# A change to a kernel

A Trainium2 kernel in raw Bass. Each change is traced through the code before it is run; then its result is given, and at the end why.

## The inputs

From the reference program:

~~~python
kernel_name = 'mk_seq_postln_d1_jaxref_r4_3ed2c7'
~~~

The reference program's inputs, by name, type and shape:

~~~text
L0_attn_x: float32 [8, 1024, 512]
L0_attn_Wq: float32 [512, 512]
L0_attn_bq: float32 [512]
L0_attn_Wk: float32 [512, 512]
L0_attn_bk: float32 [512]
L0_attn_Wv: float32 [512, 512]
L0_attn_bv: float32 [512]
L0_attn_Wo: float32 [512, 512]
L0_attn_bo: float32 [512]
L0_ffn_gate_w: float32 [1408, 512]
L0_ffn_up_w: float32 [1408, 512]
L0_ffn_down_w: float32 [512, 1408]
L0_ffn_gate_s: float32 [1408]
L0_ffn_up_s: float32 [1408]
L0_ffn_down_s: float32 [512]
~~~

## The kernel

This version passes the check below. Parts that the changes do not touch are left out, as marked.

~~~python
from contextlib import ExitStack
import concourse.bass as bass
from concourse import mybir
ALU = mybir.AluOpType
ACT = mybir.ActivationFunctionType
AX = mybir.AxisListType
F32 = mybir.dt.float32
F32R = mybir.dt.float32r
P = 128
E = 512
H = 16
D = E // H
KE = E // P
C = 4
B4 = 4
A8 = 8
I = B4 * A8
Q32 = 32
A4 = 4
OPENING = 4
DIRECT = 2
# ... lines 22 to 27 left out
OPS = 7
EPS = 1e-5
SCALE = float(D) ** -0.5
def at_least(eng, sem, count):
    if isinstance(count, int) and count <= 0:
        return
    eng.wait_ge(sem, count)
def post_ln_layer(nc, x_cols, x_rows, rope, w_qkvo, biases, ffn_w, scales, down_s, eye, head_mask, out):
# ... lines 36 to 41 left out
    UNITS = tiles // 2
# ... lines 43 to 52 left out
    T8, ROWS = 8, 4
# ... lines 54 to 57 left out
    with ExitStack() as ctx:
        def sem(name):
            return ctx.enter_context(nc.semaphore(name))
        def sb(name, shape, dt=F32, within=ctx):
            return within.enter_context(nc.sbuf_tensor(name, shape, dt))
# ... lines 63 to 81 left out
        with ExitStack() as early:
# ... lines 83 to 94 left out
            aT_hi, aT_lo = (sb(name, [P, 2, B4, P], F32R, early) for name in ("aT_hi", "aT_lo"))
# ... lines 96 to 109 left out
            pX = sb("pX", [P, 2, C * B4, A4, H], F32, early)
# ... lines 111 to 113 left out
        x_hi, x_lo = (sb(name, [P, OPS, KH, E], F32R) for name in ("x_hi", "x_lo"))
# ... lines 115 to 123 left out
        slot12 = sb("slot12", [P, 2, OPS, HALF], F32R)
# ... lines 125 to 127 left out
        slot0 = sb("slot0", [P, OPS, HALF], F32R)
# ... lines 129 to 133 left out
        Q1, Q2, Q3, Q4, Q5, Q6, Q7 = range(7)
        QK_BANK = {Q1: BANK_X, Q6: BANK_X, Q7: BANK_X, Q4: BANK_X, Q2: BANK_Z, Q5: BANK_W, Q3: BANK_W}
        K0, K1, QQ0, QQ1 = range(4)
        S1X, S2X, S3X, S4X = range(4)
        S_OF = {Q5: S1X, Q6: S2X, Q7: S3X, Q3: S4X}
        S_ORDER = (Q6, Q7, Q5, Q3)
        S_SUMMED = {Q5: 1, Q7: 2, Q6: 3, Q3: 4}
        PLAIN = 7
        B_ORDER = (Q1, Q2, PLAIN, Q3, Q5, Q6, Q7, Q4)
        T_ORDER = (Q5, Q6, Q7, Q4)
        B_AT = {Q1: 0, Q2: 1, Q6: 2, Q7: 3, Q5: 4, Q4: 5, Q3: 6}
        WQ, WK, WV, WO = range(4)
        wk_raw, wq_raw = wqk_raw[:, 0], wqk_raw[:, 1]
        B_RAW = {Q1: wk_raw[:, 0:KH], Q2: wk_raw[:, KH:KE], Q3: wq_raw[:, KH:KE], Q5: t1_raw[:, :],
                 Q6: wk_raw[:, 0:KH], Q7: wq_raw[:, 0:KH], Q4: wk_raw[:, KH:KE], PLAIN: wq_raw[:, 0:KH]}
# ... lines 149 to 153 left out
        def split_of(m):
            return (aT_hi, aT_lo) if isinstance(m, int) and m == 1 else (a_hi, a_lo)
        def raw_of(m):
            return xc1 if isinstance(m, int) and m == 1 else xc
        def operand(q, m):
            t, h = {Q1: (0, 0), Q2: (0, 1), Q4: (1, 1)}.get(q, (None, None))
# ... lines 160 to 164 left out
        ps_a = ctx.enter_context(nc.psum_tensor("ps_a", [P, 2, E], F32))
        bank_x, bank_z, bank_y = [ps_x[0], ps_s[:, 1]], ps_x[1], ps_s[:, 0]
        acc = [ps_x[2], ps_x[3], ps_a[:, 0], ps_a[:, 1]]
# ... lines 168 to 192 left out
        av_done, ahi_done, alo_done, o_done = sem("av_done"), sem("ahi_done"), sem("alo_done"), sem("o_done")
# ... lines 194 to 224 left out
        def pieces_of(m):
            pieces = []
            for o, base, width, first in ((0, 2 * HALF, HALF, 0), (1, 4 * HALF, E, 0), (2, 4 * HALF, E, PART),
                                          (3, 3 * HALF, HALF, 0), (4, HALF, HALF, 0), (5, 0, HALF, 0)):
                col, at = m * (2 * PART if width == E else PART) + first, 0
# ... lines 230 to 243 left out
        FIRST_PIECES = [sum(len(pieces_of(k)) for k in range(m)) for m in range(OPENING + 1)]
        A22, A12, A11, S1, S2, S3, S4 = range(OPS)
# ... lines 246 to 254 stand in the diff
            return x.rearrange("p k (t r) -> p k t r", r=Q32)
        B11, B21, B12, B22 = blocks(0, 0), blocks(1, 0), blocks(0, 1), blocks(1, 1)
        T1 = B12
        OPERANDS = (B11, B21, even(t2), T1, even(t3), even(t4), B22)
        T_NEEDED = {P7: 1, P5: 2, P6: 3, P4: 4}
        def in_first(n):
            return isinstance(n, int) and n == 0
        def slot_h1(n, j):
            return 3 + j if in_first(n) and 1 <= j < 4 else j % 4 if j < 8 else j % 2
# ... lines 264 to 269 stand in the diff
            return (4, 4, 3)[j % 3] * n + j // 3 + 1
        def run(eng, super_step):
# ... lines 272 to 285 left out
        def _(sp):
# ... lines 287 to 315 left out
            def first_raw(t):
                if t == 0:
                    sp.wait_ge(x1_cols_stored, 16 * C * 4)
                    sp.wait_ge(a_lo_done, 2 * (UNITS - 1))
                    sp.wait_ge(s_lo_done, 4 * (UNITS - DIRECT))
                if t == 4:
                    sp.wait_ge(v_done, 2 * UNITS)
                sp.dma_start(raw[:, t // 4, t % 4], x1_cols[t].rearrange("f e q c -> (f e) (q c)"))\
                  .then_inc(raw_first if t < ROWS else raw_loaded, 16)
# ... lines 325 to 328 left out
                  .then_inc(slot_loaded[0], 16)
            def load_v(m):
# ... lines 331 to 337 stand in the diff
            def load_residual(m, rows=(0, 1)):
                if m == 0:
                    sp.wait_ge(b_lo_done, B_ORDER.index(Q6) + 1)
                    sp.wait_ge(w_summed, T_ORDER.index(Q4) + 1)
                for t in rows:
                    at_least(sp, y_done, 2 * (m - 1) + t + 1)
                    sp.dma_start(res[:, t], x_rows2[m, :, t]).then_inc(res_loaded[t], 16)
# ... lines 345 to 361 left out
            def load_slab(m):
                if not (isinstance(m, int) and m >= UNITS):
                    at_least(sp, f_lo_done, m)
                    for o, at, slab, off, n in (pieces_of(m) if m < OPENING else halved(pieces_of(m), PIECES)):
                        dst = f_all[:, o, at:at + n]
                        sp.dma_start(dst, ffn_w[slab, :, off:off + n])\
                          .then_inc(f_loaded, 16)
# ... lines 369 to 376 left out
                sp.wait_ge(v_biased, 2 * m + 2)
                sp.dma_start(v_out2[m], v_in[:, :]).then_inc(v_stored, 16)
# ... lines 379 to 394 stand in the diff
                if s + 2 < UNITS:
                    load_x(s + 2)
            load_slab(0)
            load_x(2)
            store_v(0)
            load_v(0)
            store_v(1)
            load_slab(1)
            load_x(3)
            store_slab(0)
            for s in range(DIRECT, UNITS):
# ... lines 406 to 412 stand in the diff
                  .then_inc(slot_loaded[i], 16)
            def load_raw(n, t):
                at_least(sp, blo_done, OPS * n)
                sp.dma_start(raw[:, t // ROWS, t % ROWS], x1_cols_supers[n, t]).then_inc(raw_loaded, 16)
            def load_rows(n, h):
                if is_last(n) and h == 1:
                    sp.wait_ge(blo_done, OPS * SUPERS)
                    sp.wait_ge(z_added[1], ROWS * n)
                elif h == 0:
                    at_least(sp, z_added[1], ROWS * n)
# ... lines 423 to 429 stand in the diff
                    if isinstance(n, int):
# ... lines 431 to 440 left out
            def others(n, j):
                now, last, next_ = super_of(n, 0), super_of(n, 1), super_of(n, -1)
                tail = isinstance(n, int) and n == SUPERS
                if isinstance(n, int) and n == 0 and j == 0:
                    load_v(UNITS - 1)
# ... lines 446 to 460 left out
            def rest_of_attention(j):
                if j == 2:
                    store_x1(UNITS - 3)
                if j == 3:
                    load_residual(UNITS - 1)
# ... lines 466 to 470 left out
                if j == 4:
                    sp.wait_ge(o_done, 2 * UNITS)
# ... lines 473 to 481 left out
            def exact(n):
                now, next_ = super_of(n, 0), super_of(n, -1)
                for j in range(NJ + 1):
                    if now is not None:
                        if j > 0 and (j + 2 < NJ or next_ is not None):
                            sp.wait_ge(p_done[P3], NJ * n + j)
                            load_slot((j - 1) % 3, j + 2 if j + 2 < NJ else (j - 1) % 3)
                    others(n, j)
            def load_low(n, j):
                at_least(sp, p_done[P3], NJ * n + j)
# ... lines 492 to 500 left out
            def general(n):
                now = super_of(n, 0)
                for j in range(NJ):
                    if now is not None:
                        load_low(n, j)
                        if isinstance(n, int) and n == 0 and j < 8:
                            if j == 5:
                                sp.wait_ge(o_done, 2 * UNITS)
# ... lines 509 to 523 left out
                others(n, NJ)
            sp.wait_ge(f_hi_stored, 2 * 16 * SLABS)
# ... lines 526 to 531 stand in the diff
                run(sp, exact)
            with sp.Else():
# ... lines 534 to 537 left out
        def _(pe):
# ... lines 539 to 550 left out
            def weights_made(q):
                pe.wait_ge(b_hi_done, B_ORDER.index(q) + 1)
                pe.wait_ge(b_lo_done, B_ORDER.index(q) + 1)
# ... lines 554 to 564 left out
            def block_of_qk(q, m, ahead=None):
                t = {Q1: 0, Q2: 0, Q4: 1}.get(q)
                if t is not None:
                    inputs_of_tile(m, t)
                else:
                    pe.wait_ge(s_hi_done, 4 * (m - DIRECT) + S_ORDER.index(q) + 1)
                    pe.wait_ge(s_lo_done, 4 * (m - DIRECT) + S_ORDER.index(q) + 1)
                first = isinstance(m, int) and m == DIRECT
                if first:
                    weights_made(q)
                if q == Q1:
                    if first:
                        pe.wait_ge(q0_made, DIRECT)
                    else:
                        pe.wait_ge(k1_made, m)
                elif q == Q2:
                    if first:
                        pe.wait_ge(q1_made, DIRECT)
                    else:
                        pe.wait_ge(k0_made, m)
                    at_least(pe, y_done, 2 * (m - 3) + 1)
                elif q == Q6:
                    pe.wait_ge(qk_s1_made, m - DIRECT + 1)
                elif q == Q7:
                    pe.wait_ge(qk_u2_made, m - DIRECT + 1)
                elif q == Q4:
                    pe.wait_ge(qk_u3_made, m - DIRECT + 1)
                elif q == Q5:
                    pe.wait_ge(v_biased, 2 * m + 1)
                    pe.wait_ge(q0_made, m)
                else:
                    pe.wait_ge(q1_made, m + 1)
                hi, lo = operand(q, m)
                w_hi, w_lo = weights_of(q)
                for k in range(KH):
                    last = three(ps_x[QK_BANK[q]][:, :], hi[:, k], lo[:, k], w_hi[:, k], w_lo[:, k],
                                 k == 0 and q in (Q1, Q2, Q5), k == KH - 1, ahead if k == KH - 1 else None)
                last.then_inc(qk_done[q], 1)
            def project_v(m, t, ahead=None):
                inputs_of_tile(m, t)
                bank = BANK_Y if t else BANK_W
                if isinstance(m, int) and m == 1:
                    bank = BANK_Z if t else BANK_X
                    pe.wait_ge(k1_made if t else k0_made, 1)
                elif isinstance(m, int) and m == DIRECT:
                    pe.wait_ge(k1_made if t else k0_made, 2)
                elif not isinstance(m, int) or m > DIRECT:
                    pe.wait_ge(v_biased, 2 * (m - 1) + t + 1)
                    if t == 0:
                        pe.wait_ge(q0_made, m)
                    else:
                        pe.wait_ge(y_done, 2 * (m - 3) + 2)
                hi, lo = split_of(m)
                for k in range(KE):
                    if isinstance(m, int) and m == 0:
                        pe.wait_ge(wv_hi_done, k + 1)
                        pe.wait_ge(wv_lo_done, k + 1)
                    last = three(ps_x[bank][:, :], hi[:, t, k], lo[:, t, k], wv_hi[:, k], wv_lo[:, k],
                                 k == 0, k == KE - 1, ahead if k == KE - 1 else None)
                last.then_inc(v_done, 1)
            def project_heads(m, t):
                ending = isinstance(m, int) and m >= UNITS - 2
# ... lines 627 to 634 stand in the diff
                elif t == 0:
                    pe.wait_ge(k0_made, m + 3)
# ... lines 637 to 641 left out
                for k in range(KE):
                    last = three(ps_x[bank][:, :], aT_hi[:, t, k], aT_lo[:, t, k], wo_hi[:, k], wo_lo[:, k],
                                 k == 0, k == KE - 1)
                last.then_inc(o_done, 1)
            def inputs_of_av(m):
                pe.wait_ge(spread_done, m + 1)
                pe.wait_ge(v8_loaded, 16 * (m + 1))
                at_least(pe, ahi_done, 2 * m)
                at_least(pe, alo_done, 2 * m)
            def inputs_of_score(m):
# ... lines 652 to 659 stand in the diff
                                rows = slice(64 * r, 64 * r + 64)
                                cols = slice(256 * t + 64 * b, 256 * t + 64 * b + 64)
                                last = pe.matmul(ps_a[32 * c:32 * c + 32, r, cols]
                                                 .rearrange("p (h j) -> p j h", j=A4),
                                                 v8[rows, t, B4 * c + b], pX[rows, c // 2, 4 * b + 2 * (c % 2) + t],
                                                 start=True, stop=True, skip_group_check=True)
                last.then_inc(av_done, 1)
            def score(m, parts=range(B4)):
                for b in parts:
                    for x in range(2):
                        for g in range(A8 // 2):
                            for r in range(2):
                                rows = slice(64 * r, 64 * r + 64)
                                i = A8 * b + 2 * g + x
                                last = pe.matmul(ps_s[32 * g:32 * g + 32, r]
                                                 .rearrange("p (b c t x k) -> p b x t c k", b=B4, c=2, t=2, x=2)[:, b, x],
                                                 qT[rows, :, :, i].rearrange("p t h -> p (t h)"), kX[rows, :, i],
                                                 start=True, stop=True, skip_group_check=True)
                if B4 - 1 in parts:
                    last.then_inc(scores_done, 1)
            def step(u):
                block_of_qk(Q1, u)
                if isinstance(u, int) and u == DIRECT:
                    block_of_qk(Q2, u, lambda: inputs_of_av(u - 2))
                    weigh_values(u - 2)
                    project_v(u, 0, lambda: inputs_of_score(u - 1))
                    score(u - 1)
                else:
                    block_of_qk(Q2, u, lambda: (inputs_of_av(u - 2), inputs_of_score(u - 1)))
                    weigh_values(u - 2)
                    score(u - 1)
                    project_v(u, 0)
                block_of_qk(Q6, u)
                project_v(u, 1)
                block_of_qk(Q7, u)
                project_heads(u - 2, 0)
                block_of_qk(Q4, u)
                block_of_qk(Q5, u)
                project_heads(u - 2, 1)
# ... lines 699 to 718 stand in the diff
            plain_product(0, 0, K_HALVES, BANK_X)
            plain_product(0, 1, K_HALVES, BANK_Z)
# ... lines 721 to 724 left out
            project_v(1, 0, lambda: inputs_of_score(0))
            score(0, (0, 1))
            project_v(1, 1)
            score(0, (2, 3))
# ... lines 729 to 736 left out
            step(DIRECT)
            with pe.Fori(DIRECT + 1, UNITS - 1) as i:
# ... lines 739 to 750 stand in the diff
                    slot = slots[0] if with_lo else slots[j % 3]
                    out = (bank_x[j % 2], bank_z, bank_x[j % 2], bank_y, bank_x[j % 2], bank_x[j % 2], bank_y)[i]
                    if i == P1:
# ... lines 754 to 758 left out
                    if isinstance(n, int) and n == 0 and j == 0 and i == P5:
# ... lines 760 to 763 left out
                    if i == P1:
# ... lines 765 to 768 left out
                    elif i == P2:
# ... lines 770 to 775 left out
                    elif i == P5:
# ... lines 777 to 780 left out
                    elif i == P6:
                        pe.wait_ge(s1_done, c + 1)
                    elif i == P7:
                        pe.wait_ge(u2_done, c + 1)
                    elif i == P4:
# ... lines 786 to 788 left out
                    for k in range(KH):
                        cols = slice(k * P, k * P + P)
                        start, stop = i in (P1, P2, P5) and k == 0, k == KH - 1
# ... lines 792 to 799 left out
                def down(out, h, j, r, first, last):
                    rows = slice(r * P, r * P + P)
                    pe.matmul(out[:, :], h_hi[h][:, rows], wd[:, j], start=first, stop=False, skip_group_check=True)
# ... lines 803 to 807 left out
                def down1(n, j):
                    pe.wait_ge(h1hi_done, NJ * n + j + 1)
                    pe.wait_ge(h1lo_done, NJ * n + j + 1)
                    if isinstance(n, int) and n == 0:
                        pe.wait_ge(dn_loaded[j], 16)
                        if j == 0:
                            pe.wait_ge(y_done, 2 * UNITS)
                            pe.wait_ge(alo_done, 2 * UNITS)
# ... lines 816 to 845 left out
                def super_step(n):
# ... lines 847 to 851 left out
                    first = isinstance(n, int) and n == 0
                    for j in range(NJ):
                        downs = DOWN_LATE.get(j, ()) if first and j < 8 else (j - 2,) if j > 1 else ()
                        if with_lo:
                            if first and j == 4:
                                project_heads(UNITS - 1, 0)
                                project_heads(UNITS - 1, 1)
                            if first and j < 8:
                                for k in downs:
                                    down1(n, k)
                            for i in (P1, P2, P5, P6, P7, P4, P3):
                                if first and j == 3 and i == P4:
                                    inputs_of_av(UNITS - 1)
                                    weigh_values(UNITS - 1)
                                product(n, j, i)
                            if not (first and j < 8):
# ... lines 868 to 874 stand in the diff
                            product(n, j, P7)
                        else:
                            product(n, j, P1)
                            product(n, j, P2)
                            if first and j == 4:
                                project_heads(UNITS - 1, 0)
                                project_heads(UNITS - 1, 1)
                            product(n, j - 1, P4)
                            product(n, j - 1, P3)
                            if first and j == 3:
                                inputs_of_av(UNITS - 1)
                                weigh_values(UNITS - 1)
                            product(n, j, P6)
                            for k in downs:
                                down1(n, k)
                            product(n, j, P5)
                            product(n, j, P7)
                    down1(n, NJ - 2)
                    if not with_lo:
                        product(n, NJ - 1, P4)
                        product(n, NJ - 1, P3)
# ... lines 896 to 918 left out
        def _(act):
            def high_of_wv(k):
                act.wait_ge(wv_loaded[k], 16)
                act.activation(wv_hi[:, k], wvo_raw[:, k], ACT.Copy).then_inc(wv_hi_done, 1)
            def high_of_wo(k):
                act.wait_ge(wv_loaded[k], 2 * 16)
                act.activation(wo_hi[:, k], wvo_raw[:, k], ACT.Copy).then_inc(wo_hi_done, 1)
            def high_of_block(q):
                if q in T_ORDER:
                    act.wait_ge(w_summed, T_ORDER.index(q) + 1)
                else:
                    act.wait_ge({Q1: wk_loaded[0], Q2: wk_loaded[1], PLAIN: wq_loaded[0], Q3: wq_loaded[1]}[q], 16 * KH)
                act.activation(weights_of(q)[0], B_RAW[q], ACT.Copy).then_inc(b_hi_done, 1)
            def high_of_tile(m, t):
# ... lines 933 to 944 left out
                act.activation(split_of(m)[0][:, t].rearrange("p (h k) c -> p h k c", h=2),
                               raw_of(m)[:, 2 * t:2 * t + 2], ACT.Copy).then_inc(a_hi_done, 1)
            def high_of_sum(m, q):
# ... lines 948 to 952 left out
                act.activation(s_hi[:, S_OF[q]], x_sum[:, S_OF[q]], ACT.Copy).then_inc(s_hi_done, 1)
            def spread_k(m, t):
# ... lines 955 to 958 left out
                for c in range(C):
                    last = act.activation(kX[32 * c:32 * c + 32, t, :, c % 2], kT[32 * c:32 * c + 32], ACT.Copy)
# ... lines 961 to 966 left out
            def high_of_slab(m):
                act.wait_ge(f_summed, 4 * m + 4)
                at_least(act, f_hi_stored, 2 * 16 * m)
# ... lines 970 to 980 stand in the diff
            def normalise_x1(m):
                act.wait_ge(shift_done, m + 1)
                at_least(act, x1_stored, 16 * m)
                at_least(act, x1_turned, 2 * m)
                for t in range(2):
                    act.activation(x1_out[:, t], y[:, t], ACT.Identity, bias=shift[:, t:t + 1],
                                   scale=rstd[:, t:t + 1]).then_inc(x1_done, 1)
            def spread_p(m, parts=range(A4)):
                if isinstance(m, int) and m == 0:
# ... lines 990 to 996 stand in the diff
                                          ACT.Copy, scale=own4[:, j:j + 1])
                if A4 - 1 in parts:
                    last.then_inc(spread_done, 1)
            def high_of_x(n, i):
                if isinstance(n, int) and n == 0:
                    act.wait_ge(raw_first, 16 * ROWS)
                    if i not in (P1, P2):
                        act.wait_ge(raw_loaded, 16 * ROWS)
                    act.wait_ge(qk_done[X_OVER[i]], UNITS - DIRECT)
                else:
                    act.wait_ge(raw_loaded, 16 * (T8 * n + ROWS))
                if i in T_NEEDED:
                    act.wait_ge(t_done, 4 * n + T_NEEDED[i])
                at_least(act, p_done[i], NJ * n)
                act.activation(even(x_hi[:, i]), OPERANDS[i], ACT.Copy).then_inc(bhi_done, 1)
            def step(u):
# ... lines 1013 to 1016 left out
                high_of_heads(u - 2)
# ... lines 1018 to 1022 left out
                high_of_sum(u + 1, Q6)
                if not second:
                    normalise_x1(u - 3)
                high_of_slab(u)
                high_of_sum(u + 1, Q7)
                spread_p(u - 1)
                high_of_tile(u + 1, 1)
                high_of_sum(u + 1, Q5)
                spread_k(u, 1)
# ... lines 1032 to 1049 stand in the diff
            for k in range(1, KE):
                high_of_wv(k)
            high_of_block(Q1)
            high_of_block(Q2)
# ... lines 1054 to 1059 left out
            high_of_block(Q6)
# ... lines 1061 to 1063 left out
            high_of_block(Q7)
            high_of_block(Q4)
            high_of_slab(0)
# ... lines 1067 to 1071 left out
            spread_p(0)
            spread_k(1, 1)
            high_of_sum(2, Q6)
            high_of_sum(2, Q7)
            high_of_sum(2, Q5)
            high_of_slab(1)
# ... lines 1078 to 1082 left out
            def copy_s1(n, j):
                c = NJ * n + j
                act.wait_ge(p_done[P1], c + 1)
                at_least(act, hid1_done, c if j == 0 else c - 1)
                act.activation(sg1[:, j % 2], bank_x[j % 2][:, :], ACT.Copy).then_inc(s1_done, 1)
            def copy_u3(n, j):
                c = NJ * n + j
                act.wait_ge(p_done[P7], c + 1)
# ... lines 1091 to 1093 left out
                act.activation(hid2[:, j], bank_x[j % 2][:, :], ACT.Copy).then_inc(u3_done, 1)
# ... lines 1095 to 1098 left out
            def high_of_hid1(n, j):
# ... lines 1100 to 1104 left out
                if in_first(n):
                    if 1 <= j < 4:
                        act.wait_ge(blo_done, OPS)
                    if j == 5:
                        act.wait_ge(pT_done, 2 * UNITS)
# ... lines 1110 to 1116 stand in the diff
                act.activation(sg2[:, :], sg2[:, :], ACT.Silu, scale=gu_scale[:, 0, j:j + 1]).then_inc(silu2_done, 1)
            def copy_u2(n, j):
                act.wait_ge(p_done[P6], NJ * n + j + 1)
                at_least(act, c12_done, NJ * n + j)
                act.activation(u2[:, :], bank_x[j % 2][:, :], ACT.Copy).then_inc(u2_done, 1)
            def high_of_hid2(n, j):
# ... lines 1123 to 1129 left out
                act.activation(h_hi[slot_h2(j)][:, :], hid2[:, j], ACT.Copy).then_inc(h2hi_done, 1)
# ... lines 1131 to 1137 left out
            def super_step(n):
# ... lines 1139 to 1142 left out
                    act.dma_start(out_supers[last, 1, 2], z[:, 1, 2]).then_inc(out_stored[1], 16)
                    return
# ... lines 1145 to 1150 stand in the diff
                for j in range(NJ + 1):
                    if j > 0:
                        copy_u3(n, j - 1)
                    if first and j == 0:
# ... lines 1155 to 1158 left out
                        high_of_x(0, P4)
                        high_of_x(0, P3)
                        silu_of_c11(0, 0)
                        continue
                    if j < NJ:
                        copy_s1(n, j)
                        if first and j == 2:
                            copy_u2(n, j)
                        if first and j == 3:
                            spread_p(UNITS - 1, (2, 3))
# ... lines 1169 to 1172 left out
                    if j < NJ and not (first and j == 2):
                        copy_u2(n, j)
                    if first and j == 2:
                        spread_p(UNITS - 1, (0, 1))
                    if first and j == 3:
                        high_of_heads(UNITS - 1)
                    if first and j in (1, 3, 7):
                        normalise_x1({1: UNITS - 3, 3: UNITS - 2, 7: UNITS - 1}[j])
# ... lines 1181 to 1186 left out
                for j in range(2, NJ):
                    high_of_hid2(n, j)
                    if next_ is not None and j > 3:
                        high_of_x(next_, X_ORDER[j - 4])
# ... lines 1191 to 1194 left out
        def _(pool):
            def low_of_tile(m, t):
                pool.wait_ge(a_hi_done, 2 * m + t + 1)
                hi, lo = (a[:, t].rearrange("p (h k) c -> p h k c", h=2) for a in split_of(m))
                pool.tensor_tensor(lo, raw_of(m)[:, 2 * t:2 * t + 2], hi.bitcast(F32), ALU.subtract).then_inc(a_lo_done, 1)
            def sums_of_tiles(m):
# ... lines 1201 to 1205 left out
                pool.tensor_tensor(s3, a11, a21, ALU.subtract).then_inc(x_summed, 1)
                pool.wait_ge(x_summed, 4 * (m - DIRECT) + 1)
                pool.tensor_tensor(s2, s1, a11, ALU.subtract).then_inc(x_summed, 1)
                pool.wait_ge(x_summed, 4 * (m - DIRECT) + 3)
                pool.tensor_tensor(s4, a12, s2, ALU.subtract).then_inc(x_summed, 1)
            def low_of_sum(m, q):
                pool.wait_ge(s_hi_done, 4 * (m - DIRECT) + S_ORDER.index(q) + 1)
                i = S_OF[q]
                pool.tensor_tensor(s_lo[:, i], x_sum[:, i], s_hi[:, i].bitcast(F32), ALU.subtract).then_inc(s_lo_done, 1)
            def sum_of_weights(q):
# ... lines 1216 to 1219 left out
                elif q == Q6:
                    pool.wait_ge(wq_loaded[1], 16 * KH)
                    pool.wait_ge(w_summed, T_ORDER.index(Q5) + 1)
                    pool.wait_ge(b_lo_done, B_ORDER.index(Q1) + 1)
                    a, b = B_RAW[Q3], B_RAW[Q5]
                elif q == Q7:
                    pool.wait_ge(w_summed, T_ORDER.index(Q5) + 1)
                    pool.wait_ge(b_lo_done, B_ORDER.index(PLAIN) + 1)
                    a, b = B_RAW[Q3], B_RAW[PLAIN]
                else:
                    pool.wait_ge(w_summed, T_ORDER.index(Q6) + 1)
                    pool.wait_ge(b_lo_done, B_ORDER.index(Q2) + 1)
                    a, b = B_RAW[Q2], B_RAW[Q6]
                pool.tensor_tensor(B_RAW[q], a, b, ALU.subtract).then_inc(w_summed, 1)
# ... lines 1234 to 1238 left out
            def low_of_wo(k):
                pool.wait_ge(wo_hi_done, k + 1)
                pool.tensor_tensor(wo_lo[:, k], wvo_raw[:, k], wo_hi[:, k].bitcast(F32), ALU.subtract)\
# ... lines 1242 to 1254 left out
            def low_of_slab(m):
# ... lines 1256 to 1258 left out
                pool.tensor_tensor(f_lo[:, :, :], f_all[:, 1:10], f_hi[:, :, :].bitcast(F32), ALU.subtract)\
                    .then_inc(f_lo_done, 1)
            def sums_of_slab(m):
# ... lines 1262 to 1270 left out
                pool.tensor_tensor(s3, a11, a21, ALU.subtract).then_inc(f_summed, 1)
                pool.wait_ge(f_summed, 4 * m + 1)
                pool.tensor_tensor(s2, s1, a11, ALU.subtract).then_inc(f_summed, 1)
                pool.wait_ge(f_summed, 4 * m + 3)
                pool.tensor_tensor(s4, a12, s2, ALU.subtract).then_inc(f_summed, 1)
            def step(u):
# ... lines 1277 to 1284 left out
                if not ending:
                    low_of_tile(u + 1, 0)
                    low_of_sum(u + 1, Q6)
# ... lines 1288 to 1317 left out
            def first_sums_of_x():
# ... lines 1319 to 1321 left out
                pool.tensor_tensor(even(t3), B22, B12, ALU.subtract).then_inc(t_done, 1)
                pool.wait_ge(t_done, 1)
                pool.tensor_tensor(T1, B12, B11, ALU.subtract).then_inc(t_done, 1)
                pool.wait_ge(t_done, 2)
                pool.wait_ge(qk_done[Q4], UNITS - DIRECT)
                pool.tensor_tensor(even(t2), B22, T1, ALU.subtract).then_inc(t_done, 1)
            first_sums_of_x()
            for m in range(UNITS - 3, UNITS):
                rstd_of(m)
                if m == UNITS - 3:
                    pool.wait_ge(blo_done, OPS)
# ... lines 1333 to 1364 left out
        def _(dve):
            def low_of_wv(k):
                dve.wait_ge(wv_hi_done, k + 1)
                dve.tensor_tensor(wv_lo[:, k], wvo_raw[:, k], wv_hi[:, k].bitcast(F32), ALU.subtract)\
                   .then_inc(wv_lo_done, 1)
            def low_of_first_tile(t):
                dve.wait_ge(a_hi_done, t + 1)
                hi, lo = (a[:, t].rearrange("p (h k) c -> p h k c", h=2) for a in (a_hi, a_lo))
                dve.tensor_tensor(lo, xc[:, 2 * t:2 * t + 2], hi.bitcast(F32), ALU.subtract).then_inc(a_lo_first, 1)
            def low_of_block(q):
                dve.wait_ge(b_hi_done, B_ORDER.index(q) + 1)
                hi, lo = weights_of(q)
                dve.tensor_tensor(lo, B_RAW[q], hi.bitcast(F32), ALU.subtract).then_inc(b_lo_done, 1)
# ... lines 1378 to 1395 left out
            def second_sum_of_qk(m):
                dve.wait_ge(qk_done[Q6], m - DIRECT + 1)
                at_least(dve, turned[0], 2 * m)
                dve.tensor_tensor(qk_in[:, QQ0], ps_x[BANK_X][:, :], bias[:, WQ], ALU.add).then_inc(qk_u2_made, 1)
            def third_sum_of_qk(m):
                dve.wait_ge(qk_done[Q7], m - DIRECT + 1)
                at_least(dve, turned[0], 2 * m)
                dve.tensor_tensor(qk_in[:, QQ1], ps_x[BANK_X][:, :], bias[:, WQ], ALU.add).then_inc(qk_u3_made, 1)
            def k_of_first(m):
                dve.wait_ge(qk_done[Q2], m - DIRECT + 1)
# ... lines 1406 to 1419 left out
            def add_v_bias(m, t):
# ... lines 1421 to 1424 left out
                first = isinstance(m, int) and m == 1
                bank = ((BANK_X, BANK_Z) if first else (BANK_W, BANK_Y))[t]
# ... lines 1427 to 1439 left out
            def subtract_top(m):
# ... lines 1441 to 1445 left out
                dve.tensor_tensor(prob[:, :], scores, top[:, :].unsqueeze(2).to_broadcast([P, 2 * Q32, H]),
                                  ALU.subtract).then_inc(sub_done, 1)
# ... lines 1448 to 1454 left out
            def scale_prob(m):
                dve.wait_ge(over_done, m + 1)
                dve.tensor_tensor(prob[:, :], prob[:, :], over[:, :].unsqueeze(2).to_broadcast([P, 2 * Q32, H]),
                                  ALU.mult).then_inc(prob_done, 1)
# ... lines 1459 to 1466 left out
            def low_of_heads(m):
                at_least(dve, o_done, 2 * m)
                for r in range(2):
                    dve.wait_ge(ahi_done, 2 * m + r + 1)
                    part = [a[:, :, :, :].rearrange("p t b (g r j) -> p r (t b g) j", r=2, j=A4)[:, r]
# ... lines 1472 to 1477 stand in the diff
                dve.scalar_tensor_tensor(out=shift[:, :], in0=mean_var[:, :, 0], scalar=-1.0, in1=rstd[:, :],
                                         op0=ALU.mult, op1=ALU.mult).then_inc(shift_done, 1)
            def turn_x1(m):
                at_least(dve, x1_cols_stored, 16 * C * m)
                for t in range(2):
                    dve.wait_ge(x1_done, 2 * m + t + 1)
                    dve.transpose(x1_turn[:, t].rearrange("p f k r -> p k f r"),
                                  x1_out[:, t].rearrange("p (k f e) -> p k f e", k=KE, f=KE))\
                       .then_inc(x1_turned, 1)
            def add_residual(m, rows=(0, 1)):
                ending = isinstance(m, int) and m >= UNITS - 2
                banks = (BANK_Y, BANK_W) if ending else (BANK_Z, BANK_Y)
                for t in rows:
                    dve.wait_ge(o_done, 2 * m + t + 1)
# ... lines 1492 to 1503 left out
            def low_of_x(n, i):
                dve.wait_ge(bhi_done, at_of_x(n, i))
                dve.tensor_tensor(even(x_lo[:, i]), OPERANDS[i], even(x_hi[:, i]).bitcast(F32), ALU.subtract)\
                   .then_inc(blo_done, 1)
# ... lines 1508 to 1510 left out
            def rest_of_step(u):
# ... lines 1512 to 1517 left out
                low_of_heads(u - 2)
                subtract_top(u - 1)
                if later:
                    shift_of(u - 3)
                add_v_bias(u, 0)
                second_sum_of_qk(u)
                sums_of_prob(u - 1)
                scale_prob(u - 1)
                add_v_bias(u, 1)
                third_sum_of_qk(u)
                turn_prob(u - 1)
                if later:
                    turn_x1(u - 3)
# ... lines 1531 to 1539 left out
            def last_step(u):
                begin_step(u)
                first_sum_of_qk(u)
# ... lines 1543 to 1564 stand in the diff
                turn_q(u, 0)
            low_of_wv(0)
# ... lines 1567 to 1571 left out
            low_of_block(Q2)
# ... lines 1573 to 1585 left out
            low_of_block(Q6)
            add_v_bias(1, 0)
            dve.wait_ge(late_loaded, 16 * 3)
            dve.tensor_reduce(own4[:, :], ident[:, :].rearrange("p (r j k) -> p j r k", r=2, j=A4), AX.XY,
                              ALU.max).then_inc(own_made, 1)
            subtract_top(0)
            low_of_block(Q7)
# ... lines 1593 to 1596 left out
            scale_prob(0)
# ... lines 1598 to 1610 left out
            def sum_c22(n, j):
                c = NJ * n + j
                dve.wait_ge(p_done[P5], c + 1)
                dve.wait_ge(u3_done, c + 1)
                dve.tensor_tensor(hid2[:, j], bank_y[:, :], hid2[:, j], ALU.add).then_inc(c22_done, 1)
            def sum_c11(n, j):
                c = NJ * n + j
                dve.wait_ge(p_done[P2], c + 1)
                dve.wait_ge(s1_done, c + 1)
                dve.tensor_tensor(sg1[:, j % 2], bank_z[:, :], sg1[:, j % 2], ALU.add).then_inc(c11_done, 1)
            def hidden1(n, j):
                c = NJ * n + j
                dve.wait_ge(p_done[P4], c + 1)
# ... lines 1624 to 1629 left out
            def sum_c12(n, j):
                c = NJ * n + j
                dve.wait_ge(p_done[P3], c + 1)
# ... lines 1633 to 1635 left out
            def low_of_hid1(n, j):
                dve.wait_ge(h1hi_done, NJ * n + j + 1)
                dve.tensor_tensor(h_lo[slot_h1(n, j)][:, :], hid1[:, :], h_hi[slot_h1(n, j)][:, :].bitcast(F32), ALU.subtract)\
# ... lines 1639 to 1647 left out
            def low_of_hid2(n, j):
                dve.wait_ge(h2hi_done, NJ * n + j + 1)
                dve.tensor_tensor(h_lo[slot_h2(j)][:, :], hid2[:, j], h_hi[slot_h2(j)][:, :].bitcast(F32), ALU.subtract)\
                   .then_inc(h2lo_done, 1)
            def sum_t(n, w):
                if isinstance(n, int) and n == 0:
                    dve.wait_ge(raw_first, 16 * ROWS)
                dve.wait_ge(raw_loaded, 16 * (T8 * n + ROWS))
# ... lines 1656 to 1659 left out
                dve.tensor_tensor(out, a, b, ALU.subtract).then_inc(t_done, 1)
# ... lines 1661 to 1740 left out
            def beside_sums(j):
                if j == 2:
                    scale_prob(UNITS - 1)
# ... lines 1744 to 1750 left out
            def rest_of_attention(j):
                if j == 0:
                    low_of_x(0, P4)
                    low_of_x(0, P3)
                    shift_of(UNITS - 3)
# ... lines 1756 to 1759 left out
                if j == 3:
                    low_of_heads(UNITS - 1)
                    turn_x1(UNITS - 3)
                    shift_of(UNITS - 2)
                if j == 4:
                    add_residual(UNITS - 1, (0,))
                if j == 5:
                    shift_of(UNITS - 1)
                    turn_x1(UNITS - 2)
                if j == 8:
                    turn_x1(UNITS - 1)
            def super_step(n):
# ... lines 1772 to 1781 left out
                    normalise_row(last, 3)
                    return
# ... lines 1784 to 1798 stand in the diff
                    if j > 0:
                        sum_c22(n, j - 1)
                    if first:
# ... lines 1802 to 1806 left out
                    if j > 0:
                        hidden1(n, j - 1)
                        if not (first and j == 2):
                            sum_c12(n, j - 1)
                        if first and j == 2:
# ... lines 1812 to 1814 left out
                    if first:
# ... lines 1816 to 1818 left out
                for j in range(2, NJ):
                    low_of_hid2(n, j)
                    if next_ is not None and j > 3:
                        low_of_x(next_, X_ORDER[j - 4])
# ... lines 1823 to 1843 left out
def kernel(**inputs):
# ... lines 1845 to 1849 left out
    NB, S, _ = x.shape
    TB = S // P
    con = np.ascontiguousarray
    by_tile = x.reshape(NB, TB, A8, B4, C, E).transpose(0, 1, 4, 3, 2, 5).reshape(NB * TB, P, E)
# ... lines 1854 to 1867 left out
    arrays = {
        "x_cols": con(by_tile.reshape(NB * TB, P, KE, P).transpose(0, 3, 2, 1)),
# ... lines 1870 to 1886 left out
~~~

## The check

Each version is built for the chip and then run in the instruction-level simulator with its race detector on. The run must end, and the outputs must be finite and agree with the reference within bounds. A version can fail by a data race, a semaphore race, a deadlock, NaN or inf, wrong values, a read of memory that it has not written, or a refusal by the build. The simulator fills memory that was never written with NaN and refuses most reads of bytes that still belong to an earlier tile.

## Change 1, to the kernel above

~~~diff
--- before.py
+++ after.py
@@ -246,9 +246,10 @@
         P1, P2, P6, P5, P7, P4, P3 = range(OPS)
         WEIGHTS = (A11, A12, S2, S1, S3, A22, S4)
         X_ORDER = (P1, P2, P5, P6, P7, P4, P3)
+        X_FIRST = (P1, P2, P6, P5, P7, P4, P3)
         X_OVER = (Q1, Q2, Q6, Q7, Q5, Q4, Q3)
         def at_of_x(n, i):
-            return OPS * n + X_ORDER.index(i) + 1
+            return OPS * n + (X_FIRST if isinstance(n, int) and n == 0 else X_ORDER).index(i) + 1
         def blocks(half, rows):
             return raw[:, rows].rearrange("p t (q k r) -> p k (t q) r", k=KE, r=Q32)[:, half * KH:half * KH + KH]
         def even(x):
@@ -264,6 +265,8 @@
         def last_of_slot(n, j):
             return max((k for k in range(j) if slot_h1(n, k) == slot_h1(n, j)), default=None)
         DOWN_LATE = {5: (0, 1), 6: (2, 3), 7: (4, 5)}
+        def weighed(m):
+            return m + 2 if isinstance(m, int) and m >= UNITS - 2 else m + 1
         def slot_h2(j):
             return (2, 3, 1, 0)[j % 4]
         def in_slot(n, j):
@@ -331,7 +334,7 @@
                 if m == 0:
                     sp.wait_ge(b_lo_done, B_ORDER.index(Q5) + 1)
                     sp.wait_ge(w_summed, T_ORDER.index(Q6) + 1)
-                at_least(sp, av_done, m)
+                at_least(sp, av_done, weighed(m - 1))
                 sp.nop()
                 sp.wait_ge(v_stored, 16 * (m + 1))
                 sp.dma_start(v8[:, :], v_in2[m]).then_inc(v8_loaded, 16)
@@ -379,16 +382,18 @@
             def step(s):
                 load_residual(s - 2)
                 store_slab(s - 1)
-                load_slab(s)
                 if s == UNITS - 1:
+                    load_v(s - 1)
                     for t in range(ROWS):
                         first_raw(t)
-                load_v(s - 1)
+                    load_slab(s)
+                    for t in range(ROWS, T8):
+                        first_raw(t)
+                else:
+                    load_slab(s)
+                    load_v(s - 1)
                 if s > DIRECT:
                     store_x1(s - 3)
-                if s == UNITS - 1:
-                    for t in range(ROWS, T8):
-                        first_raw(t)
                 store_v(s)
                 if s > DIRECT:
                     store_x1_cols(s - 3)
@@ -406,7 +411,6 @@
                 step(s)
             store_slab(UNITS - 1)
             first_slot()
-            load_residual(UNITS - 2)
             def load_slot(i, j):
                 sp.dma_start(slots[i][:, :, :].bitcast(F32),
                              gu_hi[:, :, HALF * j:HALF * j + HALF].rearrange("o p c -> p o c"))\
@@ -423,7 +427,7 @@
                 else:
                     sp.wait_ge(z_added[0], ROWS * n + ROWS)
                 if isinstance(n, int) and n == 0 and h == 0:
-                    sp.wait_ge(av_done, UNITS)
+                    sp.wait_ge(av_done, weighed(UNITS - 1))
                 sp.dma_start(rows_of_x1(n, h)[:, :, :], x1_supers[n, h]).then_inc(xr_loaded[h], 16)
             def store(n, h):
                 for r in range(ROWS):
@@ -526,6 +530,7 @@
             sp.wait_ge(f_lo_stored, 2 * 16 * SLABS)
             sp.wait_ge(lo_seen, SLABS)
             load_slot(1, 1)
+            load_residual(UNITS - 2)
             load_slot(2, 2)
             sp.wait_ge(flag_set, 1)
             with sp.If(sp.value_load(all_exact[0:1, 0:1], min_val=0, max_val=1)):
@@ -627,8 +632,9 @@
                 if isinstance(m, int) and m == 0:
                     pe.wait_ge(wo_hi_done, KE)
                     pe.wait_ge(wo_lo_done, KE)
-                pe.wait_ge(ahi_done, 2 * m + 2)
-                pe.wait_ge(alo_done, 2 * m + 2)
+                by_tile = isinstance(m, int) and m == UNITS - 2
+                pe.wait_ge(ahi_done, 2 * m + (t + 1 if by_tile else 2))
+                pe.wait_ge(alo_done, 2 * m + (t + 1 if by_tile else 2))
                 if ending:
                     pe.wait_ge(y_done, 2 * (m - 1) + (2 if m == UNITS - 2 else t + 1))
                     pe.wait_ge(q0_made, UNITS if t == 1 else UNITS - 1)
@@ -652,8 +658,8 @@
                 at_least(pe, sub_done, m)
                 pe.wait_ge(turned[0], 2 * m + 2)
                 pe.wait_ge(k_spread, 2 * m + 2)
-            def weigh_values(m):
-                for t in range(2):
+            def weigh_values(m, tiles_of_unit=range(2)):
+                for t in tiles_of_unit:
                     for b in range(B4):
                         for r in range(2):
                             for c in range(C):
@@ -699,20 +705,21 @@
                 block_of_qk(Q3, u)
             def last_step(u):
                 block_of_qk(Q1, u)
-                block_of_qk(Q2, u, lambda: inputs_of_score(u - 1))
+                block_of_qk(Q2, u, lambda: inputs_of_av(u - 2))
+                weigh_values(u - 2)
+                project_v(u, 0, lambda: inputs_of_score(u - 1))
                 score(u - 1)
-                project_v(u, 0, lambda: inputs_of_av(u - 2))
-                weigh_values(u - 2)
+                block_of_qk(Q6, u)
                 project_v(u, 1)
-                block_of_qk(Q6, u)
+                block_of_qk(Q7, u)
                 project_heads(u - 2, 0)
-                block_of_qk(Q7, u)
                 block_of_qk(Q5, u)
                 project_heads(u - 2, 1)
                 inputs_of_av(u - 1)
-                weigh_values(u - 1)
+                weigh_values(u - 1, (0,))
                 block_of_qk(Q4, u)
                 block_of_qk(Q3, u)
+                weigh_values(u - 1, (1,))
             K_HALVES, Q_HALVES = (Q1, Q2), (PLAIN, Q3)
             project_v(0, 0)
             project_v(0, 1)
@@ -739,12 +746,13 @@
                 step(i)
             last_step(UNITS - 1)
             project_heads(UNITS - 2, 0)
+            inputs_of_score(UNITS - 1)
+            score(UNITS - 1, (0, 1))
             pe.wait_ge(lo_reduced, 1)
             pe.wait_ge(k1_made, UNITS)
             pe.matmul(ps_x[BANK_X][0:1, 0:1], lo_top1[:, :], ones[:, :], start=True, stop=True).then_inc(lo_joined, 1)
             project_heads(UNITS - 2, 1)
-            inputs_of_score(UNITS - 1)
-            score(UNITS - 1)
+            score(UNITS - 1, (2, 3))
             def products(with_lo):
                 def product(n, j, i):
                     c = NJ * n + j
@@ -868,7 +876,7 @@
                                 for k in downs:
                                     down1(n, k)
                         elif j == 0:
-                            for i in (P1, P2, P5, P6):
+                            for i in (P1, P2, P6, P5) if first else (P1, P2, P5, P6):
                                 product(n, j, i)
                             if last is not None:
                                 rest_of_down2(last)
@@ -970,11 +978,17 @@
                 at_least(act, f_lo_done, m)
                 act.activation(f_hi[:, :, :], f_all[:, 1:10], ACT.Copy).then_inc(f_hi_done, 1)
             def high_of_heads(m):
-                act.wait_ge(av_done, m + 1)
+                act.wait_ge(av_done, weighed(m))
                 at_least(act, o_done, 2 * m)
                 for r in range(2):
                     act.activation(aT_hi[:, :, :, :].rearrange("p t b (g r j) -> p r (t b g) j", r=2, j=A4)[:, r],
                                    ps_a[:, r].rearrange("p (x j) -> p x j", j=A4), ACT.Copy).then_inc(ahi_done, 1)
+            def high_of_heads_of_tile(m, t):
+                act.wait_ge(av_done, m + t + 1)
+                act.wait_ge(o_done, 2 * m)
+                act.activation(aT_hi[:, t].rearrange("p b (g r j) -> p r (b g) j", r=2, j=A4),
+                               ps_a[:, :, 256 * t:256 * t + 256].rearrange("p r (x j) -> p r x j", j=A4), ACT.Copy)\
+                   .then_inc(ahi_done, 1)
             def exponent(m):
                 act.wait_ge(sub_done, m + 1)
                 act.activation(prob[:, :], prob[:, :], ACT.Exp, scale=SCALE).then_inc(exp_done, 1)
@@ -990,7 +1004,7 @@
                     act.wait_ge(own_made, 1)
                     act.wait_ge(wo_lo_done, KE)
                 act.wait_ge(pT_done, 2 * m + 2)
-                at_least(act, av_done, m)
+                at_least(act, av_done, weighed(m - 1))
                 for j in parts:
                     last = act.activation(pX[:, :, :, j].rearrange("p r (n t) h -> p (r n) t h", t=2),
                                           pT[:, :, :, :].rearrange("p r (n t) (u h) -> p (r n) (t u) h", t=2, u=2)[:, :, ::3],
@@ -1032,18 +1046,18 @@
             def last_step(u):
                 high_of_sum(u, Q3)
                 top_of_slab(u - 1)
+                high_of_heads(u - 2)
+                normalise_x1(u - 3)
                 spread_k(u, 0)
                 exponent(u - 1)
-                high_of_heads(u - 2)
-                normalise_x1(u - 3)
-                high_of_slab(u)
-                spread_p(u - 1)
                 high_of_x(0, P1)
                 high_of_x(0, P2)
+                spread_p(u - 1)
+                high_of_slab(u)
+                high_of_heads_of_tile(u - 1, 0)
                 top_of_slab(u)
-                high_of_heads(u - 1)
-                high_of_x(0, P5)
                 spread_k(u, 1)
+                high_of_heads_of_tile(u - 1, 1)
             high_of_wv(0)
             high_of_tile(0, 0)
             high_of_tile(0, 1)
@@ -1110,7 +1124,7 @@
                     if j == 6:
                         act.wait_ge(spread_done, UNITS)
                     if j == 7:
-                        act.wait_ge(av_done, UNITS)
+                        act.wait_ge(av_done, weighed(UNITS - 1))
                 act.activation(h_hi[slot_h1(n, j)][:, :], hid1[:, :], ACT.Copy).then_inc(h1hi_done, 1)
             def silu_of_c12(n, j):
                 act.wait_ge(c12_done, NJ * n + j + 1)
@@ -1145,6 +1159,7 @@
                 first = isinstance(n, int) and n == 0
                 if first:
                     high_of_x(0, P6)
+                    high_of_x(0, P5)
                     high_of_x(0, P7)
                     exponent(UNITS - 1)
                     act.wait_ge(late_loaded, 16 * 3)
@@ -1472,6 +1487,11 @@
                             for a in (aT_lo, aT_hi)]
                     dve.tensor_tensor(part[0], ps_a[:, r].rearrange("p (x j) -> p x j", j=A4),
                                       part[1].bitcast(F32), ALU.subtract).then_inc(alo_done, 1)
+            def low_of_heads_of_tile(m, t):
+                dve.wait_ge(ahi_done, 2 * m + t + 1)
+                part = [a[:, t].rearrange("p b (g r j) -> p r (b g) j", r=2, j=A4) for a in (aT_lo, aT_hi)]
+                dve.tensor_tensor(part[0], ps_a[:, :, 256 * t:256 * t + 256].rearrange("p r (x j) -> p r x j", j=A4),
+                                  part[1].bitcast(F32), ALU.subtract).then_inc(alo_done, 1)
             def shift_of(m):
                 dve.wait_ge(rstd_done, m + 1)
                 at_least(dve, x1_done, 2 * m)
@@ -1543,22 +1563,22 @@
                 aggregate(u - 3)
                 k_of_first(u)
                 turn_k(u, 0)
+                low_of_heads(u - 2)
+                shift_of(u - 3)
+                turn_x1(u - 3)
                 subtract_top(u - 1)
-                shift_of(u - 3)
                 add_v_bias(u, 0)
+                second_sum_of_qk(u)
                 sums_of_prob(u - 1)
-                low_of_heads(u - 2)
+                scale_prob(u - 1)
                 add_v_bias(u, 1)
-                scale_prob(u - 1)
-                second_sum_of_qk(u)
                 turn_prob(u - 1)
+                third_sum_of_qk(u)
                 add_residual(u - 2, (0,))
-                third_sum_of_qk(u)
                 q_of_second(u)
                 turn_q(u, 1)
-                turn_x1(u - 3)
                 add_residual(u - 2, (1,))
-                low_of_heads(u - 1)
+                low_of_heads_of_tile(u - 1, 0)
                 k_of_second(u)
                 turn_k(u, 1)
                 q_of_first(u)
@@ -1784,15 +1804,16 @@
                 first = isinstance(n, int) and n == 0
                 if first:
                     aggregate(UNITS - 3)
+                    low_of_x(0, P1)
                     dve.wait_ge(lo_seen, SLABS)
                     dve.tensor_reduce(lo_top1[:, :], lo_top[:, :], AX.X, ALU.max).then_inc(lo_reduced, 1)
-                    low_of_x(0, P1)
+                    low_of_heads_of_tile(UNITS - 2, 1)
+                    low_of_x(0, P2)
                     dve.wait_ge(lo_joined, 1)
                     dve.tensor_scalar(all_exact[0:1, :], ps_x[0][0:1, 0:1], 0.0, None, ALU.is_equal).then_inc(flag_set, 1)
-                    low_of_x(0, P2)
+                    low_of_x(0, P6)
                     low_of_x(0, P5)
                     subtract_top(UNITS - 1)
-                    low_of_x(0, P6)
                     low_of_x(0, P7)
                     sum_t(0, 3)
                 for j in range(NJ + 1):
~~~

### Trace

1. Hunks in order.
- `X_FIRST`/`at_of_x`: super 0 numbers the `bhi_done` counts in the order P1, P2, P6, P5.
- `weighed(m)`: counts for `av_done`, used in `load_v`, `load_rows`, `high_of_heads`, `spread_p` and `high_of_hid1`.
- SP `step(UNITS-1)`: `load_v`, raw 0..3, slab, raw 4..7. `load_residual(UNITS-2)` moves behind `load_slot(1, 1)`.
- PE `project_heads`: for m = UNITS-2, waits `ahi_done`/`alo_done` per tile. `weigh_values` takes tiles. `last_step` is reordered, with tile 1 weighed after Q3. The last scores are split. P6 precedes P5 at j = 0 of super 0, without `with_lo`.
- ACT: `high_of_heads_of_tile`, `last_step` reordered, `high_of_x(0,P5)` moved.
- DVE: `low_of_heads_of_tile`, `last_step` reordered, start of super 0 reordered.

2. `av_done` counts. Units 0..UNITS-3 give UNITS-2. Unit UNITS-2 now increments twice, to UNITS-1 and UNITS. Unit UNITS-1 gives UNITS+1. `weighed(UNITS-3)` = UNITS-2, `weighed(UNITS-2)` = UNITS, `weighed(UNITS-1)` = UNITS+1. `spread_p(0)` asks `weighed(-1)` = 0, which `at_least` skips. A loop variable gives m + 1, correct for every middle unit. The tile copy waits `m + t + 1` = UNITS-1+t. All agree.

3. `ahi_done`/`alo_done`. Each full unit adds 2, one per bank r. The tile form adds 1 per tile, giving 2(UNITS-2)+1 and +2. `project_heads(UNITS-2, t)` asks exactly `t + 1`. `inputs_of_av(UNITS-1)` asks 2(UNITS-1), after both. `low_of_heads_of_tile` has no `o_done` wait, but its `ahi_done` wait follows ACT's `act.wait_ge(o_done, 2 * m)`, so the old `aT_lo` readers are finished.

4. Shapes. `aT_hi[:, t]` is [P,4,128]; `(g r j)` has g=16, r=2, j=4. Strides of b and g are 128 and 8, and 16*8 = 128, so `(b g)` merges to 64. The result is [P,2,64,4]. `ps_a[:, :, 256t:256t+256]` gives [P,2,64,4] too. The DVE op has one PSUM input and one SBUF input, so that rule holds. The columns equal the former x index range for tile t.

5. X order. ACT issues P1, P2 in `last_step`, then P6, P5, P7, later P4, P3. That is `X_FIRST`. DVE follows P1, P2, P6, P5, P7. P6 needs `t_done` 3, which Pool gives after `qk_done[Q4]`; PE reaches Q4 without needing P6. In `products`, P6 accumulates on `bank_x` after `s1_done` and P5 starts `bank_y`; they are separate banks. The first-super wait at P5 is left out, but it is keyed on `i == P5` and travels with it.

6. Can SP's new order block? `load_v(UNITS-2)` wants `av_done` UNITS-2, from `weigh_values(u - 2)` right after Q2. Raw 0..3 want `s_lo_done` 4*(UNITS-DIRECT), whose last ACT half is `high_of_sum(u, Q3)`, first in ACT's step. Slab UNITS-1 now comes after that. A Pool order putting `sums_of_slab(u)` before `low_of_sum(u, Q3)` would make a cycle, but Pool's lines 1277 to 1284 are left out, so no claim rests on it. Raw 4 wants `v_done` 2*UNITS. That needs no store of `x1` unit UNITS-4: `normalise_x1(UNITS-4)` asks only for `x1_stored` 16*(UNITS-4), from earlier stores.

7. PE, DVE and ACT in `last_step`. Q2 → weigh(u-2) → `high_of_heads(u-2)` → `low_of_heads(u-2)` → shift → normalise → `turn_x1` → `subtract_top(u-1)` is a forward chain. `exponent`, `scale_prob`, `turn_prob`, `spread_p` and weigh(u-1, tile 0) follow. ACT's P1/P2 copies before `spread_p` want `raw_first`, supplied by step 6's chain. `third_sum_of_qk` wants Q7, which precedes the weighing. No cycle appears in the printed lines.

8. Tail. DVE increments `lo_reduced`, then the tile-1 `alo_done`, then waits `lo_joined`. PE waits `lo_reduced`, issues the join, then asks for tile-1 `alo_done`. Each side finds its need already issued. `load_residual(UNITS-2)` precedes SP's `flag_set` wait, while its `y_done` needs come from unit UNITS-3 in `last_step`. The consumer's exact place is in left-out lines.

9. Banks of `ps_a`. Shape [P, 2, 512] fp32 is one 2 KiB bank per r. Before, all of `weigh_values(m)` ended before any evacuation, and ACT on bank 1 overlapped DVE on bank 0 only. Now tile 0 is columns 0..255 of both banks and tile 1 is columns 256..511 of the same two banks. PE issues weigh tile 0 (`av_done` = UNITS-1), Q4, Q3, then weigh tile 1. ACT's tile-0 read starts from `av_done` = UNITS-1. What makes weigh tile 1 wait for that read?

10. Waits between: Q4 takes `inputs_of_tile`, `s_*`-free, plus `qk_u3_made`; Q3 takes `s_hi_done`, `s_lo_done` and `q1_made` >= UNITS. `q1_made` belongs to `q_of_second(u)`, which DVE issues before `low_of_heads_of_tile(u - 1, 0)`. `s_hi_done` for Q3 is ACT's first act of the step. `inputs_of_av(u - 1)` came before tile 0. None follows `ahi_done` or `alo_done` of 2(UNITS-2)+1. So ACT's read and DVE's read of tile 0 are both unordered with PE's tile-1 writes to the same banks and the same quadrants.

11. Does disjointness of columns save it? By the Trainium skill's PSUM page, a TensorE write against a ScalarE or VectorE access in one bank × quadrant collides even at disjoint columns, and the guard must be by bank, not address. ACT reads all 128 partitions and PE writes all four 32-partition groups, so quadrants do not separate them. ACT reaches tile 0 only after `high_of_slab(u)`, which can land near the tile-1 weighing.

12. ACT tile 1 against DVE tile 0, same banks: `spread_k(u, 1)` stands before `high_of_heads_of_tile(u - 1, 1)`, and its K turn comes after DVE's tile-0 read. Its wait line is left out, but that pair looks ordered. The PE pair has no such line.

13. Weighing. Counts, shapes and the visible dependency chains hold. The fault met first would be the unordered access to the two `ps_a` banks between weigh tile 1 and the tile-0 evacuations. The remaining doubt is whether the detector counts by bank or by bytes; by bytes the columns are disjoint and the version would pass. The forecast is a data race of the bank-conflict kind.

Verdict before the run: it fails with a data race (chance of passing: 42 in 100).

### Result

The version failed with a data race.

~~~text
PsumBankConflict: PSUM bank conflict (core 0): Activation READ(ps_a) and the earlier PE WRITE(ps_a) both use PSUM bank 6, partitions 0-31, and nothing orders them: the earlier instruction is PE instruction #6781 and engine Activation is only synchronized with PE instructions through #6768.
Prior Instruction I-3270 :  PE Matmult out=[dt.float32@ps_a_set+256:[[1024, 32], [1, 4], [4, 16]]] in=[dt.float32@pX_set+64:[[2048, 64], [1, 64]], dt.float32@v8_set+512:[[1024, 64], [1, 32]]] start_tensor_calc=True stop_tensor_calc=True tile_size=(64, 32) tile_position=(0, 0) 
Current Instruction I-8906 : ACT Activation wait:S[o_done]>=60 out=[dt.float32r@aT_hi_set:[[1024, 128], [4, 2], [8, 64], [1, 4]]] in=[dt.float32@ps_a_set:[[1024, 128], [512, 2], [1, 256]], 0, 1, 0] func=ActivationFunctionType.Copy  update:S[ahi_done]++1
~~~

## Trying a fix

Steps 9 to 11 found this. `ps_a_set+256` is the first tile-1 product; `aT_hi_set` with `o_done` >= 60 is ACT's tile-0 copy. PE must await both tile-0 evacuations before `weigh_values(u - 1, (1,))`. Waiting there keeps the split and also orders ACT's tile-1 read after DVE's tile-0 read.

~~~diff
--- before.py
+++ after.py
@@ -720,4 +720,6 @@
                 block_of_qk(Q4, u)
                 block_of_qk(Q3, u)
+                pe.wait_ge(ahi_done, 2 * (u - 1) + 1)
+                pe.wait_ge(alo_done, 2 * (u - 1) + 1)
                 weigh_values(u - 1, (1,))
             K_HALVES, Q_HALVES = (Q1, Q2), (PLAIN, Q3)
~~~

With u = UNITS - 1, both counts mean exactly that ACT and DVE have finished tile 0. The printed producers need tile 0's `av_done`, the heads of u - 2 and earlier Q products, none of them tile 1, so no cycle shows. Tile-1 readers still wait for `av_done` UNITS and for `ahi_done`. The risk is a left-out wait in the reordered DVE steps, or a second race in the split scores or moved loads. Chance of passing: 82 in 100.

The patched version passed the check.

The run confirms that the wait between the weighings removes the conflict and that the reordered steps finish in the simulator; the patched version was not run on a chip. The patch cures the fault. `alo_done` 61 comes after DVE's wait for `ahi_done` 61, so the separate `ahi_done` wait adds no order. Given up is any overlap of tile 1's weighing with tile 0's evacuation. The try's list of what the producers need was not complete: ACT's tile-0 copy also stands behind `high_of_x(0, P1)`, `high_of_x(0, P2)` and `high_of_slab(u)`, which wait for `raw_first` and for Pool's `f_summed`. Pool's order is left out, so that these close no cycle is shown by the run and not by the printed lines.

## Why change 1 failed

The guard must go by bank and quadrant, not by address. The Trainium skill's PSUM page states that a TensorE write against a ScalarE or VectorE access collides even at disjoint columns. A chip would be exposed to error 1004 and wrong reads if the two overlap in time (not run).

In the passing kernel `high_of_heads` waited for an `av_done` count that came after both tiles, so no write of that unit remained.

The trace in hindsight. The forecast was right, and steps 9 to 11 decided it. With UNITS = 32 the counts recompute: `av_done` 31 and 32 for unit 30, 33 for unit 31; `ahi_done` 61 and 62. Step 6 left Pool's order open, and step 12 rested on a wait of `spread_k` that is left out. The result settles the doubt of step 13: the detector goes by bank and partitions, since columns 0..255 and 256 onward are disjoint.

The DVE tile-0 read that step 10 adds is unordered in the printed lines too, but the message does not name it. The patched version orders it through `alo_done`, and with it the pair of step 12: ACT's tile-1 read waits for `av_done` 32, which PE now gives only after DVE's tile-0 read.

To carry over. When one signal after a group of matmuls is split so that evacuation can start earlier, check whether the later matmuls write the same PSUM bank and quadrant as the early read; disjoint columns do not separate them, so the two need an order. Either the later matmuls wait for every early reader, for which one wait serves where the last reader is itself ordered after the others, or the readers wait for the later matmuls, as they did before the split.
